# A change to a kernel

A Trainium2 kernel in raw Bass for eight cores. Each change is traced through the code before it is run; then its result is given, and at the end why.

## The inputs

From the reference program:

~~~python
kernel_name = 'mk_adj_resnorm_d1_adj_256_c655f7'
_drawn_inputs = setup_inputs
def setup_inputs(seed: int = 0):
    np.random.seed(seed)
    _w = jnp.asarray
    def _rec_inputs():
        import jax
        import jax.numpy as jnp
        _gk = jax.random.key(seed)
        x = -0.0005207 + 1.001 * jax.random.normal(jax.random.fold_in(_gk, 1), (8, 2048, 256), jnp.float32)
        _a = jax.random.bernoulli(jax.random.fold_in(_gk, 2), 0.015625, (8, 2048, 2048))
        _a = jnp.logical_or(_a, jnp.swapaxes(_a, -1, -2))
        _a = jnp.logical_or(_a, jnp.eye(2048, dtype=bool))
        adj = _a.astype(jnp.int32)
        return x, adj
    x, adj = _rec_inputs()
    def _L0_gnn_setup():
        import jax, jax.numpy as jnp
        import numpy as np
        NEG_INF = -1000000000.0
        LRELU_ALPHA = 0.2
        key = jax.random.key(seed)
        k1, k2, k3, k4, k5 = jax.random.split(key, 5)
        B, N, Din, H, F = (8, 1024, 256, 4, 64)
        X = jax.random.normal(k1, (B, N, Din), dtype=jnp.float32)
        A = jax.random.randint(k2, (B, N, N), 0, 2).astype(jnp.int32)
        W = jax.random.normal(k3, (Din, H * F), dtype=jnp.float32) * np.sqrt(2.0 / (Din + H * F))
        a_src = jax.random.normal(k4, (H, F), dtype=jnp.float32) * np.sqrt(2.0 / (1 + F))
        a_dst = jax.random.normal(k5, (H, F), dtype=jnp.float32) * np.sqrt(2.0 / (1 + F))
        return {'X': X, 'A': A, 'W': W, 'a_src': a_src, 'a_dst': a_dst}
    _L0_gnn_all = _L0_gnn_setup()
    _L0_gnn_in = {k: v for k, v in _L0_gnn_all.items() if k in ('W', 'a_src', 'a_dst', )}
    del _L0_gnn_all
    return {
        "x": x,
        "adj": adj,
        "L0_gnn_W": _L0_gnn_in["W"],
        "L0_gnn_a_src": _L0_gnn_in["a_src"],
        "L0_gnn_a_dst": _L0_gnn_in["a_dst"],
    }
def setup_inputs(seed=0):
    import zlib
    import numpy as np
    out = dict(_drawn_inputs(seed))
    spreads = {}
    factors = {}
    for name, (base, spread) in spreads.items():
        noise = np.random.default_rng([zlib.crc32(name.encode()), seed]).standard_normal(out[name].shape)
        drawn = base * np.exp(spread * noise) if base else spread * noise
        out[name] = jnp.asarray(drawn.astype(out[name].dtype))
    for name, factor in factors.items():
        out[name] = (out[name] * factor).astype(out[name].dtype)
    return out
~~~

## The kernel

This version passes the check below. Parts that the changes do not touch are left out, as marked.

~~~python
import numpy as np
import concourse.bass as bass
from concourse import mybir
from contextlib import ExitStack
F32, F16 = mybir.dt.float32, mybir.dt.float16
# ... lines 6 to 12 stand in the diff
    P = 128
    DC = D // P
    NJ = N // P
    HALF = N // 2
    NI = HALF // P
    NU = 2 * H
    CJ = 4
    NCH = NJ // CJ
    M = NU * NCH
    C = F + 1
    V = 2 * C
    NBANKS = 8
    SLOTS = 4
    UNIT_BANKS = 2 * NI // SLOTS
    FIRST_AUX = 6
# ... lines 28 to 33 stand in the diff
    SBR = 3
    SLOPE = 0.2
    ONE = 8
    ONES = ONE * 0x01010101
    BIG = float(2.0 ** 100)
# ... lines 39 to 42 left out
    H1 = 2
    P1 = SD + H1 * F
# ... lines 45 to 51 stand in the diff
    x_tiles = x.rearrange("(t p) d -> p t d", p=P)
    out_tiles = out.rearrange("(t p) d -> p t d", p=P)
    adj_tiles = adjT.rearrange("(t p) i -> t p i", p=P)
    ctx = ExitStack()
    with ctx:
        def sb(name, shape, dt):
            return ctx.enter_context(nc.sbuf_tensor(name, shape, dt))
        def pb(name, shape, dt):
            return ctx.enter_context(nc.psum_tensor(name, shape, dt))
        def sem(name):
            return ctx.enter_context(nc.semaphore(name))
        adj_in = sb("adj_in", [P, ARING, HALF], I32)
        adj_code = sb("adj_code", [P, 2, NJ, HALF], U8)
        sign = sb("sign", [P, SRING, CJ, HALF], U8)
        pos = sb("pos", [P, RING, CJ, HALF], U8)
        neg = sb("neg", [P, RING, CJ, HALF], U8)
        s_bc = sb("s_bc", [P, SBR, HALF], F32)
        xT_sb = sb("xT_sb", [P, DC, N], F32)
        w_aug = sb("w_aug", [P, DC, SD + D], F32)
        wh = sb("wh", [P, H, NJ, C], F32)
# ... lines 72 to 78 stand in the diff
        top_row = sb("top_row", [H, 1], F32)
        top_diag = sb("top_diag", [H, H], F32)
        squares = sb("squares", [P, H + NX], F32)
        x_square = sb("x_square", [P, 1], F32)
        w_square = sb("w_square", [P, H], F32)
        w_top = sb("w_top", [P, H], F32)
        w_inv = sb("w_inv", [P, H], F32)
# ... lines 86 to 88 left out
        edge_n = sb("edge_n", [P, 2, H, NJ], F32)
        lift = sb("lift", [P, H, NJ], F32)
        x_mean = sb("x_mean", [P, 2, DC], F32)
        fold = sb("fold", [P, H, C], F32)
        ones = sb("ones", [P, P], F32)
# ... lines 94 to 97 left out
        id32 = sb("id32", [P, P], F32)
# ... lines 99 to 102 left out
        expo = sb("expo", [P, 2, NI, F], F32)
# ... lines 104 to 107 left out
        half_power = sb("half_power", [P, H], F32)
        rstd = sb("rstd", [P, NJ], F32)
# ... lines 110 to 116 stand in the diff
        x_sum = expo[:, :, :, :].rearrange("p a t f -> p (a t f)").rearrange("p (c n) -> p c n", c=DC)
        res = xT_sb[:, :, :].rearrange("p c n -> p (c n)").rearrange("p (t d) -> p t d", d=D)
# ... lines 119 to 130 stand in the diff
            first = it % SLOTS * C
            return banks[:, bank_of(u, it, g), first:first + C]
        def bank_sums(u, lo, hi, g):
            return banks[:, bank_of(u, lo, g), 0:(hi - lo) * C].rearrange("p (t c) -> p t c", c=C)
        def unit_sums(u, g):
            first = bank_of(u, 0, g)
# ... lines 137 to 148 stand in the diff
        res_loaded = [sem(f"res_loaded{i}") for i in range(2)]
        out_stored = sem("out_stored")
        consts_made = sem("consts_made")
# ... lines 152 to 158 stand in the diff
        sd_kept = sem("sd_kept")
        wh1_kept = sem("wh1_kept")
# ... lines 161 to 164 left out
        xsum_steps = sem("xsum_steps")
        tops_made = sem("tops_made")
# ... lines 167 to 169 left out
        factor_steps = sem("factor_steps")
        squares_made = sem("squares_made")
        squares_shared = sem("squares_shared")
        square_steps = sem("square_steps")
        w_top_made = sem("w_top_made")
        w_inv_steps = sem("w_inv_steps")
        xmean_steps = sem("xmean_steps")
        exps_made = sem("exps_made")
        mean_made = sem("mean_made")
        fold_made = sem("fold_made")
# ... lines 180 to 189 stand in the diff
        pos_made = sem("pos_made")
        neg_made = sem("neg_made")
# ... lines 192 to 201 left out
        out_by_scalar = sem("out_by_scalar")
        shift_made = sem("shift_made")
# ... lines 204 to 238 stand in the diff
            def load_adj(n):
                if n >= ARING:
                    sp.wait_ge(adj_coded, n - ARING + 1)
                half, t = n // NJ, n % NJ
                sp.dma_start(adj_in[:, n % ARING, :], adj_tiles[t, :, half * HALF:(half + 1) * HALF]
                             ).then_inc(adj_loaded[n % ARING], 16)
            def load_s(u):
                half, h = of_unit(u)
                if u >= SBR:
                    sp.wait_ge(scalar_signs, NCH * (u - SBR + 1))
                    sp.wait_ge(vector_signs, vsigns(NCH * (u - SBR + 1) - 1))
                sp.dma_start(s_bc[:, u % SBR, :],
                             s_rows[h:h + 1, half * HALF:(half + 1) * HALF].to_broadcast([P, HALF])
                             ).then_inc(s_loaded[u % SBR], 16)
            def load_res(half):
                sp.dma_start(res[:, half * NI:(half + 1) * NI, :], x_tiles[:, half * NI:(half + 1) * NI, :]
# ... lines 255 to 278 stand in the diff
            load_res(0)
            for n in range(NJ, NJ + ARING):
                load_adj(n)
# ... lines 282 to 291 left out
            for t in range(0, NI, 2):
                sp.wait_ge(out_made, t + 2)
                sp.dma_start(out_tiles[:, t:t + 2, :], res[:, t:t + 2, :]).then_inc(out_stored, 16)
            for g, (lo, hi) in enumerate(END):
                sp.wait_ge(out_by_scalar, min(hi, END_SCALAR))
                if hi > END_SCALAR:
                    sp.wait_ge(out_made, NI + hi - END_SCALAR)
                sp.dma_start(out_tiles[:, NI + lo:NI + hi, :], res[:, NI + lo:NI + hi, :]).then_inc(out_stored, 16)
# ... lines 300 to 333 stand in the diff
            pool.memset(one_row[:, :], 1.0).then_inc(consts_made, 1)
            pool.memset(zeros[:, :], 0.0).then_inc(consts_made, 1)
# ... lines 336 to 357 stand in the diff
        @block.scalar
        def _(act):
            def keep_proj1(b):
                n = min(PB, NJ - PB * b)
                src = acc[:, b, 0:n * P1].rearrange("p (t c) -> p t c", c=P1)
                act.wait_ge(proj1_made, b + 1)
                act.activation(sd[:, :, PB * b:PB * b + n], src[:, :, 0:SD].rearrange("p t c -> p c t"), ACT.Copy
                               ).then_inc(sd_kept, 1)
                act.activation(wh[:, 0:H1, PB * b:PB * b + n, 0:F],
                               src[:, :, SD:P1].rearrange("p t (h f) -> p h t f", f=F), ACT.Copy).then_inc(wh1_kept, 1)
            def keep_sbc(i):
                act.wait_ge(sbc_made, i + 1)
                act.activation(s_bc[:, 0, i * 512:(i + 1) * 512], s_spread[:, i, :], ACT.Copy).then_inc(sbc_kept, 1)
            def keep_proj2(r):
                act.wait_ge(proj2_made, r + 1)
                act.activation(wh[:, H1:H, 2 * r:2 * r + 2, 0:F],
                               aux[:, (r + 1) % 2, 0:2 * P2].rearrange("p (t h f) -> p h t f", t=2, f=F), ACT.Copy
                               ).then_inc(wh_kept, 1)
            def signs(m, lo=0, hi=CJ):
                u, c = m // NCH, m % NCH
# ... lines 378 to 384 stand in the diff
                    act.wait_ge(pos_made, m - SRING + 1)
                    act.wait_ge(neg_made, m - SRING + 1)
                for i in range(lo, min(hi, ON_SCALAR[m])):
                    a = act.activation(sign[:, m % SRING, i, :].bitcast(F8), s_bc[:, u % SBR, :], ACT.Relu,
# ... lines 389 to 405 stand in the diff
            def square(i, src, scale):
                n = src.shape[-1]
                if i:
                    act.wait_ge(squares_made, i)
# ... lines 410 to 454 stand in the diff
                signs(m)
                if u < H - 1 and c >= 2:
# ... lines 457 to 459 left out
                if m == NCH:
# ... lines 461 to 463 left out
            def end_exp(g):
                lo, hi = END[g]
                act.wait_ge(heads_made, U + 1 + g)
                act.activation(expo[:, U % 2, lo:hi, :], head[:, U % 2, lo:hi, :], ACT.Exp).then_inc(elu_exp, 1)
# ... lines 468 to 477 left out
        def _(dve):
            def code(n):
                half, t = n // NJ, n % NJ
                dve.wait_ge(adj_loaded[n % ARING], 16 * (n // ARING + 1))
                dve.tensor_scalar(adj_code[:, half, t, :], adj_in[:, n % ARING, :], 0.0, float(ONE),
                                   ALU.is_gt, ALU.mult).then_inc(adj_coded, 1)
            def signs(m):
                u, c = m // NCH, m % NCH
                h = u % H
                if ON_SCALAR[m] == CJ:
                    return
                if m == 0:
                    dve.wait_ge(sbc_kept, 2)
                elif u:
                    dve.wait_ge(s_loaded[u % SBR], 16 * (u // SBR + (u % SBR != 0)))
                if m >= SRING:
                    dve.wait_ge(pos_made, m - SRING + 1)
                    dve.wait_ge(neg_made, m - SRING + 1)
                for i in range(ON_SCALAR[m], CJ):
                    dve.tensor_scalar(sign[:, m % SRING, i, :], s_bc[:, u % SBR, :],
                                      neg_d[:, h, CJ * c + i:CJ * c + i + 1], float(ONE), ALU.is_gt, ALU.mult
                                      ).then_inc(vector_signs, 1)
            def pos_mask(m):
                half, c = m // NCH // H, m % NCH
                dve.wait_ge(adj_coded, NJ * half + CJ * (c + 1))
                dve.wait_ge(scalar_signs, m + 1)
                if vsigns(m):
                    dve.wait_ge(vector_signs, vsigns(m))
                if m >= RING:
                    dve.wait_ge(sums_added, NI * (m - RING + 1))
                dve.tensor_tensor(words(pos[:, m % RING, :, :]), words(sign[:, m % SRING, :, :]),
                                  words(adj_code[:, half, CJ * c:CJ * (c + 1), :]), ALU.bitwise_and
                                  ).then_inc(pos_made, 1)
            def neg_mask(m):
                half, c = m // NCH // H, m % NCH
# ... lines 513 to 540 stand in the diff
                dve.wait_ge(sums_added, NI * NCH * (u + 1))
                if u == 0:
                    dve.wait_ge(fold_added, 1)
                    dve.wait_ge(exps_made, 3)
                dve.tensor_tensor(by_bank(row[:, u % 2, :, :]), unit_sums(u, 0),
                                  by_bank(lift[:, h, half * NI:(half + 1) * NI].unsqueeze(2).to_broadcast([P, NI, C])),
                                  ALU.mult).then_inc(sums_lifted, 1)
            def join_sums(u):
                dve.wait_ge(sums_lifted, u + 1)
                dve.tensor_tensor(by_bank(row[:, u % 2, :, :]), by_bank(row[:, u % 2, :, :]), unit_sums(u, 1),
                                  ALU.add).then_inc(rows_made, 1)
            def make_recip(u):
                dve.wait_ge(rows_made, u + 1)
                dve.reciprocal(recip[:, u % 2, :], row[:, u % 2, :, F]).then_inc(recip_steps, 1)
# ... lines 555 to 564 left out
            def res_of(u):
                half, h = of_unit(u)
                return res[:, half * NI:(half + 1) * NI, h * F:(h + 1) * F]
            def add_exp(u):
                dve.wait_ge(res_loaded[u // H], 16)
                dve.wait_ge(elu_exp, u + 1)
                dve.scalar_tensor_tensor(res_of(u), expo[:, u % 2, :, :], 1.0, res_of(u), ALU.min, ALU.add
                                         ).then_inc(elu_steps, 1)
            def add_head(u):
# ... lines 574 to 651 stand in the diff
            signs(NCH)
            dve.wait_ge(mean_made, 1)
            dve.tensor_tensor(fold[:, :, 0:F], aux[:, 1, 0:D].rearrange("p (h f) -> p h f", f=F),
                              w_inv[:, :].unsqueeze(2).to_broadcast([P, H, F]), ALU.mult).then_inc(fold_made, 1)
            dve.wait_ge(fold_made, 2)
            for i in range(3):
# ... lines 658 to 660 left out
                dve.tensor_scalar(fold_part[:, i, :, :], rest, 1.0, None, ALU.mult).then_inc(fold_split, 1)
# ... lines 662 to 666 left out
            def norm_stats(t, part=None):
                cols = slice(0, D) if part is None else (slice(0, EARLY), slice(EARLY, D))[part]
                dve.bn_stats(stats[:, t % NI, part or 0, :], res[:, t, cols]).then_inc(norm_steps, 1)
# ... lines 670 to 674 left out
            def norm_out(t):
                dve.tensor_scalar(res[:, t, :], res[:, t, :], moments[:, t, 0:1], rstd[:, t:t + 1],
                                  ALU.subtract, ALU.mult).then_inc(out_made, 1)
# ... lines 678 to 680 left out
            for m in range(NCH, M):
# ... lines 682 to 719 left out
                if m in (NCH * (H + 2), NCH * (H + 2) + 1):
                    part = m - NCH * (H + 2)
# ... lines 722 to 726 left out
            def end_lift(g):
                lo, hi = END[g]
                dve.wait_ge(sums_added, NI * (M - 1) + hi)
                dve.tensor_tensor(row[:, U % 2, lo:hi, :], bank_sums(U, lo, hi, 0),
                                  lift[:, H - 1, NI + lo:NI + hi].unsqueeze(2).to_broadcast([P, hi - lo, C]),
                                  ALU.mult).then_inc(sums_lifted, 1)
            def end_join(g):
                lo, hi = END[g]
                dve.wait_ge(sums_lifted, U + g + 1)
                dve.tensor_tensor(row[:, U % 2, lo:hi, :], row[:, U % 2, lo:hi, :], bank_sums(U, lo, hi, 1),
                                  ALU.add).then_inc(rows_made, 1)
            def end_recip(g):
                rows = slice(*END[g])
                dve.wait_ge(rows_made, U + g + 1)
                dve.reciprocal(recip[:, U % 2, rows], row[:, U % 2, rows, F]).then_inc(recip_steps, 1)
# ... lines 742 to 746 left out
            def end_head(g):
                rows = slice(*END[g])
                dve.wait_ge(recip_steps, 2 * U + 2 * g + 2)
                dve.tensor_tensor(head[:, U % 2, rows, :], row[:, U % 2, rows, 0:F],
                                  recip_w[:, U % 2, rows].unsqueeze(2).to_broadcast([P, END[g][1] - END[g][0], F]),
                                  ALU.mult).then_inc(heads_made, 1)
            def end_rows(g):
                return res[:, NI + END[g][0]:NI + END[g][1], (H - 1) * F:D]
            def end_add_exp(g):
                dve.wait_ge(elu_exp, U + g + 1)
                dve.scalar_tensor_tensor(end_rows(g), expo[:, U % 2, slice(*END[g]), :], 1.0, end_rows(g),
                                         ALU.min, ALU.add).then_inc(elu_steps, 1)
            def end_add_head(g):
                dve.wait_ge(elu_steps, 2 * U + 2 * g + 1)
                dve.scalar_tensor_tensor(end_rows(g), head[:, U % 2, slice(*END[g]), :], 0.0, end_rows(g),
                                         ALU.max, ALU.add).then_inc(elu_steps, 1)
# ... lines 763 to 779 left out
            def end_shift(g):
                lo, hi = END[g]
                dve.wait_ge(rstd_made, 2 + g)
                dve.scalar_tensor_tensor(shift[:, lo:hi], moments[:, NI + lo:NI + hi, 0], -1.0, rstd[:, NI + lo:NI + hi],
                                         ALU.mult, ALU.mult).then_inc(shift_made, 1)
# ... lines 785 to 816 left out
        def _(pe):
            def project1(t):
                for c in range(DC):
                    m = pe.matmul(p1_of(t), xT_sb[:, c, t * P:(t + 1) * P], w_aug[:, c, 0:P1],
                                  start=(c == 0), stop=(c == DC - 1))
# ... lines 822 to 831 stand in the diff
                    pe.wait_ge(wh_kept, r - 1)
                for k in range(2):
                    t = 2 * r + k
                    for c in range(DC):
                        m = pe.matmul(aux[:, (r + 1) % 2, k * P2:(k + 1) * P2], xT_sb[:, c, t * P:(t + 1) * P],
                                      w_aug[:, c, P1:SD + D], start=(c == 0), stop=(c == DC - 1))
                m.then_inc(proj2_made, 1)
            def open_chunk(m):
# ... lines 840 to 849 stand in the diff
            def add_fold(u, part, start):
                for i in range(3):
                    m = pe.matmul(bank_sums(u, part * SLOTS, (part + 1) * SLOTS, 1), one_row[0:1, :],
                                  fold_part[0:1, i, u % H, :].unsqueeze(1).to_broadcast([1, SLOTS, C]),
# ... lines 854 to 864 left out
            def add_sums(m, it):
                u, c = m // NCH, m % NCH
                for g, mask in enumerate((pos, neg)):
                    for k in range(CJ):
                        j = CJ * c + k
                        for lo in (0, C):
                            i = pe.matmul(slot_of(u, it, g), mask[:, m % RING, k, it * P:(it + 1) * P].bitcast(F8),
                                          val_rows[:, u % H, g, j, lo:lo + C], start=False, stop=False,
                                          skip_group_check=True)
                i.then_inc(sums_added, 1)
            def chunk(m):
                u, c = m // NCH, m % NCH
                if c == 0:
                    open_unit(u)
# ... lines 879 to 917 stand in the diff
            for c in range(DC):
                i = pe.matmul(aux[:, 1, 0:D], x_mean[:, 1, c:c + 1].to_broadcast([P, P]), w_aug[:, c, SD:SD + D],
                              start=(c == 0), stop=(c == DC - 1))
            i.then_inc(mean_made, 1)
            chunk(3)
# ... lines 923 to 929 left out
    args = [nc.dram_tensor("xT", (d, n), F32, kind="ExternalInput").ap(),
            nc.dram_tensor("x", (n, d), F32, kind="ExternalInput").ap(),
            nc.dram_tensor("adjT", (n, n), I32, kind="ExternalInput").ap(),
            nc.dram_tensor("w", (d, h * f), F32, kind="ExternalInput").ap(),
            nc.dram_tensor("a_src", (h, f), F32, kind="ExternalInput").ap(),
            nc.dram_tensor("a_dst", (h, f), F32, kind="ExternalInput").ap(),
# ... lines 936 to 951 left out
~~~

## The check

Each version is built for the chip and then run in the instruction-level simulator with its race detector on. The run must end, and the outputs must be finite and agree with the reference within bounds. A version can fail by a data race, a semaphore race, a deadlock, NaN or inf, wrong values, a read of memory that it has not written, or a refusal by the build. The simulator fills memory that was never written with NaN and refuses most reads of bytes that still belong to an earlier tile.

## Change 1, to the kernel above

~~~diff
--- before.py
+++ after.py
@@ -6,7 +6,7 @@
 F8, I32, U8, BF16 = mybir.dt.float8e4, mybir.dt.int32, mybir.dt.uint8, mybir.dt.bfloat16
 ALU, ACT, AX = mybir.AluOpType, mybir.ActivationFunctionType, mybir.AxisListType
 NCORES = 8
-ON_SCALAR = ((1, 4, 4, 3) + (4, 4, 4, 4) + (4, 4, 4, 3) + (4, 3, 4, 3) + (4, 3, 4, 3) * 4)
+ON_SCALAR = ((2, 3, 4, 4) + (4, 4, 4, 4) + (4, 4, 4, 3) + (4, 3, 4, 3) + (4, 3, 4, 3) * 4)
 def gat_resnorm(nc, xT, x, adjT, w, a_src, a_dst, out):
     D, N = xT.shape
     H, F = a_src.shape
@@ -28,6 +28,8 @@
     SD = 2 * H
     XB = 512
     NX = N // XB
+    XLOADS = 2
+    XL = N // XLOADS
     RING = 5
     SRING = 3
     ARING = 6
@@ -45,7 +47,7 @@
     P2 = (H - H1) * F
     PB = 512 // P1
     NB1 = -(-NJ // PB)
-    WARM = 11
+    WARM = (6, 8)
     NR2 = NJ // 2
     XSMALL = 2.0 ** -12
     s_rows = nc.dram_tensor("s_rows", (H, N), F32).ap()
@@ -72,7 +74,7 @@
         sd = sb("sd", [P, SD, NJ], F32)
         sT = sb("sT", [H * NJ, P], F32)
         val_rows = sb("val_rows", [P, H, 2, NJ, V], F16)
-        scaled = sb("scaled", [P, 4, NJ // 2, C], F32)
+        scaled = sb("scaled", [P, 2, NJ, C], F32)
         neg_d = sb("neg_d", [P, H, NJ], F32)
         big_d = sb("big_d", [P, H, NJ], F32)
         top = sb("top", [P, H], F32)
@@ -110,7 +112,7 @@
         shift = sb("shift", [P, NI], F32)
         pre_n = neg[:, RING - 1, :, :].rearrange("p k n -> p (k n)").bitcast(F32)
         pre_p = pos[:, RING - 1, :, :].rearrange("p k n -> p (k n)").bitcast(F32)
-        a_bc = pre_n[:, 0:2 * D].rearrange("p (i d) -> p i d", i=2)
+        a_row = pre_n[0:1, 0:2 * D]
         a_prod = pre_p[:, 0:DC * 2 * D].rearrange("p (c i d) -> p c i d", c=DC, i=2)
         warm = sign[:, SRING - 1, 0, :].bitcast(F16)
         squared = head[:, :, :, :].rearrange("p a t f -> p (a t f)").rearrange("p (c n) -> p c n", c=DC)
@@ -119,12 +121,14 @@
         banks = pb("banks", [P, NBANKS, 512], F32)
         acc = banks[:, 0:FIRST_AUX, :]
         aux = banks[:, FIRST_AUX:NBANKS, :]
+        a_spread = aux[:, 1, 0:2 * D].rearrange("p (i d) -> p i d", i=2)
+        s_spread = aux[:, 0:HALF // 512, :]
         last1 = (NJ - PB * (NB1 - 1)) * P1
-        top_turned = acc[0:H, NB1 - 1, last1:last1 + P]
-        D_spread = acc[:, NB1 - 1, last1 + P:last1 + P + H]
-        s_spread = acc[:, 0:HALF // 512, :]
-        squares_spread = aux[:, 0, 0:H + NX]
-        sT_turned = aux[0:H * NJ, 0, 0:P]
+        after1 = acc[:, NB1 - 1, last1:512]
+        top_turned = after1[0:H, 0:P]
+        sT_turned = after1[0:H * NJ, P:2 * P]
+        D_spread = after1[:, 2 * P:2 * P + H]
+        squares_spread = after1[:, 2 * P + H:2 * P + 2 * H + NX]
         def bank_of(u, it, g):
             return UNIT_BANKS * (u % 2) + 2 * g + it // SLOTS
         def slot_of(u, it, g):
@@ -137,12 +141,12 @@
             return banks[:, first:first + 2, 0:SLOTS * C].rearrange("p b (t c) -> p b t c", c=C)
         def by_bank(t):
             return t.rearrange("p (b t) c -> p b t c", t=SLOTS)
-        def tiles_of(part):
-            return slice(part * NJ // 2, (part + 1) * NJ // 2)
         def p1_of(t):
             return acc[:, t // PB, (t % PB) * P1:(t % PB + 1) * P1]
         w_loaded = sem("w_loaded")
-        xT_loaded = [sem(f"xT_loaded{i}") for i in range(NX)]
+        a_loaded = sem("a_loaded")
+        a_shared = sem("a_shared")
+        xT_loaded = [sem(f"xT_loaded{i}") for i in range(XLOADS)]
         adj_loaded = [sem(f"adj_loaded{i}") for i in range(ARING)]
         s_stored = sem("s_stored")
         s_loaded = [sem(f"s_loaded{i}") for i in range(SBR)]
@@ -152,7 +156,6 @@
         ident_made = sem("ident_made")
         warm_made = sem("warm_made")
         waug_steps = sem("waug_steps")
-        waug_by_pool = sem("waug_by_pool")
         proj1_made = sem("proj1_made")
         sbc_made = sem("sbc_made")
         sbc_kept = sem("sbc_kept")
@@ -180,10 +183,8 @@
         d_flipped = sem("d_flipped")
         big_made = sem("big_made")
         scaled_by_vector = sem("scaled_by_vector")
-        scaled_by_pool = sem("scaled_by_pool")
         highs_by_scalar = sem("highs_by_scalar")
         lows_by_vector = sem("lows_by_vector")
-        lows_by_pool = sem("lows_by_pool")
         adj_coded = sem("adj_coded")
         scalar_signs = sem("scalar_signs")
         vector_signs = sem("vector_signs")
@@ -204,35 +205,20 @@
         var_made = sem("var_made")
         rstd_made = sem("rstd_made")
         out_made = sem("out_made")
-        VPIECES = 4
-        VECTOR_PIECES = 1
-        SCALAR_HIGHS = VPIECES
         END = [(t, t + SLOTS) for t in range(0, NI, SLOTS)]
         END_SCALAR = NI - 3
         NFACTOR = 5
-        XWIDTHS = [XB >> (i + 1) for i in range(3)]
-        NXSUM = NX - 1 + len(XWIDTHS)
+        FIRST = ((0, CJ), (CJ, NJ))
         def vsigns(m):
             return sum(CJ - ON_SCALAR[i] for i in range(m + 1))
-        def wait_values(eng, h, part):
-            eng.wait_ge(lows_by_vector, VECTOR_PIECES + 2 * h)
-            if h == 0:
-                eng.wait_ge(lows_by_pool, 2 * (part + 1) - VECTOR_PIECES)
-        def place_of(n):
-            return n % 2 + (2 if n >= VECTOR_PIECES else 0)
-        def head_values(h, g):
-            return val_rows[:, h, g, :, :]
-        def head_scaled(g):
-            return scaled[:, 2 * g:2 * g + 2, :, :].rearrange("p a t c -> p (a t) c")
-        def piece(n):
-            return n // VPIECES, n % VPIECES // 2, n % 2
+        def values_by(h, g):
+            return 2 * h + g + 3
+        def wait_values(eng, h, c):
+            eng.wait_ge(lows_by_vector, values_by(h, 1) if h or c else 2)
         def of_unit(u):
             return u // H, u % H
         def words(t):
             return t.rearrange("p k n -> p (k n)").bitcast(I32)
-        def weigh(eng, c):
-            return eng.tensor_tensor(a_prod[:, c, :, :], a_bc[:, :, :],
-                                     w_aug[:, c, SD:SD + D].unsqueeze(1).to_broadcast([P, 2, D]), ALU.mult)
         block = ctx.enter_context(nc.Block())
         @block.sync
         def _(sp):
@@ -255,24 +241,22 @@
                              ).then_inc(res_loaded[half], 16)
             sp.dma_start(w_aug[:, :, SD:SD + D], w.rearrange("(c p) d -> p c d", p=P)).then_inc(w_loaded, 16)
             for i, a in enumerate((a_src, a_dst)):
-                sp.dma_start(a_bc[:, i, :], a.rearrange("(o h) f -> o (h f)", o=1).to_broadcast([P, D])
-                             ).then_inc(w_loaded, 16)
-            for b in range(NX):
-                sp.dma_start(xT_sb[:, :, b * XB:(b + 1) * XB],
-                             xT[:, b * XB:(b + 1) * XB].rearrange("(c p) n -> p c n", p=P)
+                sp.dma_start(a_row[:, i * D:(i + 1) * D], a.rearrange("(o h) f -> o (h f)", o=1)).then_inc(a_loaded, 16)
+            for b in range(XLOADS):
+                sp.dma_start(xT_sb[:, :, b * XL:(b + 1) * XL],
+                             xT[:, b * XL:(b + 1) * XL].rearrange("(c p) n -> p c n", p=P)
                              ).then_inc(xT_loaded[b], 16)
-                if b == 1:
-                    load_adj(0)
-            for n in range(1, 7):
+            for n in range(8):
                 load_adj(n)
             sp.wait_ge(sT_kept, 1)
             sp.dma_start(s_rows.rearrange("h (t p) -> (h t) p", p=P), sT[:, :]).then_inc(s_stored, 16)
-            load_adj(7)
+            load_adj(8)
+            load_adj(9)
             sp.wait_ge(s_stored, 16)
             load_s(1)
+            for n in range(10, NJ):
+                load_adj(n)
             load_s(2)
-            for n in range(8, NJ):
-                load_adj(n)
             sp.wait_ge(proj2_made, NR2)
             sp.wait_ge(xsum_steps, NX - 1)
             sp.wait_ge(squares_made, H + NX)
@@ -300,34 +284,12 @@
             sp.wait_ge(out_stored, 16 * (NI // 2 + len(END)))
         @block.gpsimd
         def _(pool):
-            def factors_of(n):
-                h, part, g = piece(n)
-                return (wh[:, h, tiles_of(part), :],
-                        edge_n[:, g, h, tiles_of(part)].unsqueeze(2).to_broadcast([P, NJ // 2, C]))
-            def scale_values(n):
-                if n == VECTOR_PIECES:
-                    pool.wait_ge(factor_steps, NFACTOR)
-                    pool.wait_ge(w_inv_steps, 2)
-                if n - VECTOR_PIECES >= 2:
-                    pool.wait_ge(lows_by_pool, n - VECTOR_PIECES - 1)
-                pool.tensor_tensor(scaled[:, place_of(n), :, :], *factors_of(n), ALU.mult).then_inc(scaled_by_pool, 1)
-            def low_values(n):
-                h, part, g = piece(n)
-                pool.wait_ge(highs_by_scalar, n + 1)
-                pool.tensor_tensor(val_rows[:, h, g, tiles_of(part), C:V], scaled[:, place_of(n), :, :],
-                                   val_rows[:, h, g, tiles_of(part), 0:C], ALU.subtract).then_inc(lows_by_pool, 1)
-            def make_values(lo, hi):
-                scale_values(lo)
-                for n in range(lo, hi):
-                    if n + 1 < hi:
-                        scale_values(n + 1)
-                    low_values(n)
             def norm_rstd(i, t, n):
                 pool.wait_ge(var_made, i + 1)
                 pool.tensor_tensor(rstd[:, t:t + n], var_eps[:, t:t + n], minus_half[:, 0:n], ALU.pow
                                    ).then_inc(rstd_made, 1)
+            pool.memset(ones[:, :], 1.0).then_inc(consts_made, 1)
             pool.memset(id32[:, :], 0.0).then_inc(consts_made, 1)
-            pool.memset(ones[:, :], 1.0).then_inc(consts_made, 1)
             pool.memset(fold[:, :, F:C], TINY).then_inc(fold_made, 1)
             pool.memset(minus_half[:, :], -0.5).then_inc(consts_made, 1)
             pool.memset(half_power[:, :], 0.5).then_inc(consts_made, 1)
@@ -336,22 +298,16 @@
             pool.wait_ge(consts_made, 6)
             pool.affine_select(out=id32[:, :], in_=id32[:, :], compare_op=ALU.not_equal, fill=1.0, base=0,
                                pattern=[[-1, P]], channel_multiplier=1).then_inc(ident_made, 1)
-            pool.wait_ge(w_loaded, 16 * 3)
-            weigh(pool, DC - 1).then_inc(waug_by_pool, 1)
             pool.wait_ge(xT_loaded[0], 16)
             for b in range(1, NX):
-                pool.wait_ge(xT_loaded[b], 16)
+                if b * XB == XL:
+                    pool.wait_ge(xT_loaded[1], 16)
                 if b >= 2:
                     pool.wait_ge(xsum_steps, b - 1)
                 pool.tensor_tensor(x_sum[:, :, :], xT_sb[:, :, 0:XB] if b == 1 else x_sum[:, :, :],
                                    xT_sb[:, :, b * XB:(b + 1) * XB], ALU.add).then_inc(xsum_steps, 1)
             pool.wait_ge(square_steps, 2)
             pool.tensor_tensor(w_top[:, :], w_square[:, :], half_power[:, :], ALU.pow).then_inc(w_top_made, 1)
-            make_values(VECTOR_PIECES, VPIECES)
-            for i, n in enumerate(XWIDTHS):
-                pool.wait_ge(xsum_steps, NX - 1 + i)
-                pool.tensor_tensor(x_sum[:, :, 0:n], x_sum[:, :, 0:n], x_sum[:, :, n:2 * n], ALU.add
-                                   ).then_inc(xsum_steps, 1)
             norm_rstd(0, 0, NI)
             for g, (lo, hi) in enumerate(END):
                 norm_rstd(1 + g, NI + lo, hi - lo)
@@ -378,7 +334,7 @@
                 h = u % H
                 if u == 0 and lo == 0:
                     act.wait_ge(sbc_kept, 2)
-                    act.wait_ge(big_made, 1)
+                    act.wait_ge(big_made, 1 if m == 0 else 2)
                 elif c == 0:
                     act.wait_ge(s_loaded[u % SBR], 16 * (u // SBR + (u % SBR != 0)))
                 if m >= SRING:
@@ -389,17 +345,13 @@
                                        bias=big_d[:, h, CJ * c + i:CJ * c + i + 1], scale=BIG, saturate=False)
                 if hi >= ON_SCALAR[m]:
                     a.then_inc(scalar_signs, 1)
-            def high_values(n):
-                h, part, g = piece(n)
-                if n < VECTOR_PIECES:
-                    act.wait_ge(scaled_by_vector, n + 1)
-                else:
-                    act.wait_ge(scaled_by_pool, n - VECTOR_PIECES + 1)
-                act.activation(val_rows[:, h, g, tiles_of(part), 0:C], scaled[:, place_of(n), :, :], ACT.Copy
-                               ).then_inc(highs_by_scalar, 1)
+            def first_highs(i, g):
+                act.wait_ge(scaled_by_vector, 2 * i + g + 1)
+                t = slice(*FIRST[i])
+                act.activation(val_rows[:, 0, g, t, 0:C], scaled[:, g, t, :], ACT.Copy).then_inc(highs_by_scalar, 1)
             def head_highs(h, g):
-                act.wait_ge(scaled_by_vector, VECTOR_PIECES + 2 * (h - 1) + g + 1)
-                act.activation(head_values(h, g)[:, :, 0:C], head_scaled(g), ACT.Copy).then_inc(highs_by_scalar, 1)
+                act.wait_ge(scaled_by_vector, values_by(h, g))
+                act.activation(val_rows[:, h, g, :, 0:C], scaled[:, g, :, :], ACT.Copy).then_inc(highs_by_scalar, 1)
             def head_exp(u):
                 act.wait_ge(heads_made, u + 1)
                 act.activation(expo[:, u % 2, :, :], head[:, u % 2, :, :], ACT.Exp).then_inc(elu_exp, 1)
@@ -410,45 +362,50 @@
                 act.activation(squared[:, :, 0:n], src, ACT.Square, scale=scale, accum_out=squares[:, i:i + 1]
                                ).then_inc(squares_made, 1)
             def square_x(b):
-                act.wait_ge(xT_loaded[b], 16)
+                act.wait_ge(xT_loaded[b * XB // XL], 16)
                 square(H + b, xT_sb[:, :, b * XB:(b + 1) * XB], XSMALL)
-            act.wait_ge(w_loaded, 16 * 3)
+            def keep_big(i, lo, hi):
+                act.wait_ge(sd_kept, -(-hi // PB))
+                act.activation(big_d[:, :, lo:hi], sd[:, H:SD, lo:hi], ACT.Copy, scale=BIG).then_inc(big_made, 1)
+            act.wait_ge(w_loaded, 16)
             for h in range(H):
                 square(h, w_aug[:, :, SD + h * F:SD + (h + 1) * F], 1 / XSMALL)
-            for b in range(NX - 1):
-                square_x(b)
+            square_x(0)
+            square_x(1)
             keep_proj1(0)
             keep_proj1(1)
-            square_x(NX - 1)
+            keep_big(0, 0, 2 * PB)
+            square_x(2)
+            square_x(3)
+            keep_sbc(0)
+            keep_sbc(1)
+            signs(0)
             for b in range(2, NB1):
                 keep_proj1(b)
+            keep_big(1, 2 * PB, NJ)
             act.wait_ge(sT_made, 1)
             act.activation(sT[:, :], sT_turned, ACT.Copy).then_inc(sT_kept, 1)
-            act.wait_ge(sd_kept, NB1)
-            act.activation(big_d[:, :, :], sd[:, H:SD, :], ACT.Copy, scale=BIG).then_inc(big_made, 1)
-            keep_proj2(0)
+            signs(1, 0, 1)
             act.wait_ge(factor_steps, 1)
             act.activation(edge[:, 0, :, :], shifted[:, :, :], ACT.Exp).then_inc(exps_made, 1)
             act.activation(edge[:, 1, :, :], shifted[:, :, :], ACT.Exp, scale=SLOPE).then_inc(exps_made, 1)
-            keep_sbc(0)
-            keep_sbc(1)
-            signs(0)
-            high_values(0)
+            keep_proj2(0)
+            signs(1, 1, 2)
+            first_highs(0, 0)
+            first_highs(0, 1)
             keep_proj2(1)
-            high_values(1)
+            signs(1, 2, CJ)
             keep_proj2(2)
-            signs(1)
+            first_highs(1, 0)
+            first_highs(1, 1)
+            signs(2)
             keep_proj2(3)
-            high_values(2)
-            high_values(3)
             keep_proj2(4)
-            signs(2)
-            keep_proj2(5)
-            signs(3)
-            keep_proj2(6)
-            keep_proj2(7)
             act.wait_ge(factor_steps, 3)
             act.activation(lift[:, :, :], above[:, 1, :, :], ACT.Exp, scale=1 - SLOPE).then_inc(exps_made, 1)
+            signs(3)
+            for r in range(5, NR2):
+                keep_proj2(r)
             head_highs(1, 0)
             for m in range(NCH, M):
                 u, c = m // NCH, m % NCH
@@ -513,28 +470,26 @@
                 dve.scalar_tensor_tensor(words(neg[:, m % RING, :, :]), words(sign[:, m % SRING, :, :]), ONES,
                                          words(adj_code[:, half, CJ * c:CJ * (c + 1), :]),
                                          ALU.bitwise_xor, ALU.bitwise_and).then_inc(neg_made, 1)
-            def scale_values():
-                h, part, g = piece(0)
-                dve.tensor_tensor(scaled[:, place_of(0), :, :], wh[:, h, tiles_of(part), :],
-                                  edge_n[:, g, h, tiles_of(part)].unsqueeze(2).to_broadcast([P, NJ // 2, C]),
+            def first_scale(i, g):
+                t = slice(*FIRST[i])
+                dve.tensor_tensor(scaled[:, g, t, :], wh[:, 0, t, :],
+                                  edge_n[:, g, 0, t].unsqueeze(2).to_broadcast([P, FIRST[i][1] - FIRST[i][0], C]),
                                   ALU.mult).then_inc(scaled_by_vector, 1)
-            def low_values():
-                h, part, g = piece(0)
-                dve.wait_ge(highs_by_scalar, 1)
-                dve.tensor_tensor(val_rows[:, h, g, tiles_of(part), C:V], scaled[:, place_of(0), :, :],
-                                  val_rows[:, h, g, tiles_of(part), 0:C], ALU.subtract).then_inc(lows_by_vector, 1)
+            def first_lows(i, g):
+                t = slice(*FIRST[i])
+                dve.wait_ge(highs_by_scalar, 2 * i + g + 1)
+                dve.tensor_tensor(val_rows[:, 0, g, t, C:V], scaled[:, g, t, :], val_rows[:, 0, g, t, 0:C],
+                                  ALU.subtract).then_inc(lows_by_vector, 1)
             def head_scale(h, g):
-                if h == 1 and g == 1:
-                    dve.wait_ge(lows_by_pool, SCALAR_HIGHS - VECTOR_PIECES)
                 if h == H1 and g == 0:
                     dve.wait_ge(wh_kept, NR2)
-                dve.wait_ge(lows_by_vector, VECTOR_PIECES + (2 * (h - 2) + g + 1 if h > 1 else 0))
-                dve.tensor_tensor(head_scaled(g), wh[:, h, :, :],
+                dve.wait_ge(lows_by_vector, values_by(h - 1, g))
+                dve.tensor_tensor(scaled[:, g, :, :], wh[:, h, :, :],
                                   edge_n[:, g, h, :].unsqueeze(2).to_broadcast([P, NJ, C]), ALU.mult
                                   ).then_inc(scaled_by_vector, 1)
             def head_lows(h, g):
-                dve.wait_ge(highs_by_scalar, SCALAR_HIGHS + 2 * (h - 1) + g + 1)
-                dve.tensor_tensor(head_values(h, g)[:, :, C:V], head_scaled(g), head_values(h, g)[:, :, 0:C],
+                dve.wait_ge(highs_by_scalar, values_by(h, g))
+                dve.tensor_tensor(val_rows[:, h, g, :, C:V], scaled[:, g, :, :], val_rows[:, h, g, :, 0:C],
                                   ALU.subtract).then_inc(lows_by_vector, 1)
             def lift_sums(u):
                 half, h = of_unit(u)
@@ -574,78 +529,90 @@
                 dve.wait_ge(elu_steps, 2 * u + 1)
                 dve.scalar_tensor_tensor(res_of(u), head[:, u % 2, :, :], 0.0, res_of(u), ALU.max, ALU.add
                                          ).then_inc(elu_steps, 1)
+            def flip_d(lo, hi):
+                dve.wait_ge(sd_kept, -(-hi // PB))
+                dve.tensor_scalar(neg_d[:, :, lo:hi], sd[:, H:SD, lo:hi], -1.0, None, ALU.mult).then_inc(d_flipped, 1)
             dve.memset(warm, 0.0).then_inc(warm_made, 1)
-            dve.wait_ge(w_loaded, 16 * 3)
-            for c in range(DC - 1):
-                weigh(dve, c).then_inc(waug_steps, 1)
+            dve.wait_ge(w_loaded, 16)
+            dve.wait_ge(a_shared, 1)
             for c in range(DC):
-                if c < DC - 1:
-                    dve.wait_ge(waug_steps, c + 1)
-                else:
-                    dve.wait_ge(waug_by_pool, 1)
+                dve.tensor_tensor(a_prod[:, c, :, :], w_aug[:, c, SD:SD + D].unsqueeze(1).to_broadcast([P, 2, D]),
+                                  a_spread, ALU.mult).then_inc(waug_steps, 1)
+            for c in range(DC):
+                dve.wait_ge(waug_steps, c + 1)
                 dve.tensor_reduce(w_aug[:, c, 0:SD], a_prod[:, c, :, :].rearrange("p i (h f) -> p (i h) f", f=F),
                                   AX.X, ALU.add).then_inc(waug_steps, 1)
-            for n in range(3):
-                code(n)
-            dve.wait_ge(sd_kept, NB1)
-            dve.tensor_reduce(top[:, :], sd[:, H:SD, :], AX.X, ALU.max).then_inc(tops_made, 1)
-            dve.tensor_scalar(neg_d[:, :, :], sd[:, H:SD, :], -1.0, None, ALU.mult).then_inc(d_flipped, 1)
+            flip_d(0, 2 * PB)
+            code(0)
+            code(1)
+            dve.wait_ge(d_flipped, 1)
+            signs(0)
+            code(2)
             dve.wait_ge(squares_shared, 1)
             dve.tensor_reduce(x_square[:, :], squares_spread[:, H:H + NX], AX.X, ALU.add).then_inc(square_steps, 1)
             dve.wait_ge(square_steps, 1)
             dve.tensor_scalar(w_square[:, :], squares_spread[:, 0:H], x_square[:, 0:1], FLOOR, ALU.mult, ALU.max
                               ).then_inc(square_steps, 1)
+            code(3)
+            pos_mask(0)
+            dve.wait_ge(w_top_made, 1)
+            dve.reciprocal(w_inv[:, :], w_top[:, :]).then_inc(w_inv_steps, 1)
+            dve.tensor_scalar(wh[:, :, :, F], w_top[:, :].unsqueeze(2).to_broadcast([P, H, NJ]), 1.0, None, ALU.mult
+                              ).then_inc(w_inv_steps, 1)
+            neg_mask(0)
+            code(4)
+            dve.wait_ge(sd_kept, NB1)
+            dve.tensor_reduce(top[:, :], sd[:, H:SD, :], AX.X, ALU.max).then_inc(tops_made, 1)
+            flip_d(2 * PB, NJ)
+            code(5)
             dve.wait_ge(tops_turned, 1)
             dve.tensor_reduce(top_row[:, :], top_turned, AX.X, ALU.max).then_inc(diag_steps, 1)
             dve.wait_ge(diag_steps, 1)
             dve.wait_ge(ident_made, 1)
             dve.tensor_scalar(top_diag[:, :], id32[0:H, 0:H], top_row[:, 0:1], None, ALU.mult).then_inc(diag_steps, 1)
-            code(3)
+            code(6)
             s, d = sd[:, 0:H, :], sd[:, H:SD, :]
             D_bc = D_spread.unsqueeze(2).to_broadcast([P, H, NJ])
             dve.wait_ge(tops_shared, 1)
             dve.tensor_tensor(shifted[:, :, :], d, D_bc, ALU.subtract).then_inc(factor_steps, 1)
             dve.tensor_tensor(above[:, 0, :, :], s, D_bc, ALU.add).then_inc(factor_steps, 1)
-            dve.wait_ge(w_top_made, 1)
-            dve.reciprocal(w_inv[:, :], w_top[:, :]).then_inc(w_inv_steps, 1)
-            dve.tensor_scalar(wh[:, :, :, F], w_top[:, :].unsqueeze(2).to_broadcast([P, H, NJ]), 1.0, None, ALU.mult
-                              ).then_inc(w_inv_steps, 1)
+            dve.wait_ge(d_flipped, 2)
+            signs(1)
             dve.wait_ge(factor_steps, 2)
             dve.tensor_scalar(above[:, 1, :, :], above[:, 0, :, :], 0.0, REACH, ALU.max, ALU.min).then_inc(factor_steps, 1)
-            dve.wait_ge(exps_made, 2)
             dve.wait_ge(w_inv_steps, 2)
             for g in range(2):
+                dve.wait_ge(exps_made, g + 1)
                 dve.scalar_tensor_tensor(edge_n[:, g, :, :], edge[:, g, :, :], VSCALE,
                                          w_inv[:, :].unsqueeze(2).to_broadcast([P, H, NJ]), ALU.mult, ALU.mult
                                          ).then_inc(factor_steps, 1)
-            dve.wait_ge(factor_steps, NFACTOR)
-            scale_values()
-            dve.wait_ge(d_flipped, 1)
-            signs(0)
-            pos_mask(0)
-            low_values()
-            neg_mask(0)
-            signs(1)
-            for n in range(4, 8):
+            dve.wait_ge(wh1_kept, NB1)
+            for g in range(2):
+                dve.wait_ge(factor_steps, NFACTOR - 1 + g)
+                first_scale(0, g)
+            code(7)
+            first_lows(0, 0)
+            first_lows(0, 1)
+            first_scale(1, 0)
+            pos_mask(1)
+            first_scale(1, 1)
+            neg_mask(1)
+            first_lows(1, 0)
+            code(8)
+            first_lows(1, 1)
+            for n in range(9, 12):
                 code(n)
-            pos_mask(1)
-            neg_mask(1)
-            for n in range(8, 11):
-                code(n)
-            signs(2)
-            code(11)
             pos_mask(2)
             head_scale(1, 0)
             neg_mask(2)
             head_scale(1, 1)
             for n in range(12, 15):
                 code(n)
-            dve.wait_ge(xsum_steps, NXSUM)
-            dve.tensor_reduce(x_mean[:, 0, :], x_sum[:, :, 0:XWIDTHS[-1]], AX.X, ALU.add).then_inc(xmean_steps, 1)
-            signs(3)
+            dve.wait_ge(xsum_steps, NX - 1)
+            dve.tensor_reduce(x_mean[:, 0, :], x_sum[:, :, :], AX.X, ALU.add).then_inc(xmean_steps, 1)
+            code(NJ - 1)
             dve.wait_ge(xmean_steps, 1)
             dve.tensor_scalar(x_mean[:, 1, :], x_mean[:, 0, :], TINY / N, None, ALU.mult).then_inc(xmean_steps, 1)
-            code(NJ - 1)
             pos_mask(3)
             neg_mask(3)
             head_lows(1, 0)
@@ -822,10 +789,9 @@
                 if t % PB == PB - 1 or t == NJ - 1:
                     m.then_inc(proj1_made, 1)
             def spread_s(i):
-                for k in range(512 // P):
-                    t = i * 512 // P + k
-                    m = pe.matmul(s_spread[:, i, k * P:(k + 1) * P], id32[0:NJ, t:t + 1].to_broadcast([NJ, P]),
-                                  sT[0:NJ, :], start=True, stop=True)
+                for c in range(DC):
+                    m = pe.matmul(s_spread[:, i, :], w_aug[:, c, 0:1].to_broadcast([P, P]),
+                                  xT_sb[:, c, i * 512:(i + 1) * 512], start=(c == 0), stop=(c == DC - 1))
                 m.then_inc(sbc_made, 1)
             def project2(r):
                 if r >= 2:
@@ -840,10 +806,8 @@
                 u, c = m // NCH, m % NCH
                 pe.wait_ge(pos_made, m + 1)
                 pe.wait_ge(neg_made, m + 1)
-                if c == 0:
-                    wait_values(pe, u % H, 0)
-                if c == NCH // 2:
-                    wait_values(pe, u % H, 1)
+                if c < 2:
+                    wait_values(pe, u % H, c)
             def clear(u, b):
                 pe.matmul(banks[:, UNIT_BANKS * (u % 2) + b, 0:SLOTS * C], zeros[:, 0:P], zeros[:, :],
                           start=True, stop=False, skip_group_check=True)
@@ -879,39 +843,48 @@
                 open_chunk(m)
                 for it in range(NI):
                     add_sums(m, it)
+            def warm_up(n):
+                for i in range(n):
+                    pe.matmul(aux[:, 0, :], warm[:, 0:P], warm, start=True, stop=True)
             pe.wait_ge(warm_made, 1)
-            for i in range(WARM):
-                pe.matmul(aux[:, 0, :], warm[:, 0:P], warm, start=True, stop=True)
-            pe.wait_ge(waug_steps, 2 * DC - 1)
-            for t in range(NJ):
-                if t % (XB // P) == 0:
-                    pe.wait_ge(xT_loaded[t * P // XB], 16)
+            warm_up(WARM[0])
+            pe.wait_ge(consts_made, 1)
+            pe.wait_ge(a_loaded, 32)
+            pe.matmul(aux[:, 1, 0:2 * D], ones[0:1, :], a_row, start=True, stop=True).then_inc(a_shared, 1)
+            warm_up(WARM[1])
+            pe.wait_ge(waug_steps, 2 * DC)
+            pe.wait_ge(xT_loaded[0], 16)
+            for t in range(NJ // 2):
                 project1(t)
+            for i in range(HALF // 512):
+                spread_s(i)
             pe.wait_ge(squares_made, H + NX)
+            pe.matmul(squares_spread, ones[:, :], squares[:, :], start=True, stop=True).then_inc(squares_shared, 1)
+            pe.wait_ge(xT_loaded[1], 16)
+            for t in range(NJ // 2, NJ):
+                project1(t)
+            pe.wait_ge(sbc_kept, HALF // 512)
+            project2(0)
             pe.wait_ge(consts_made, 6)
-            pe.matmul(squares_spread, ones[:, :], squares[:, :], start=True, stop=True).then_inc(squares_shared, 1)
-            project2(0)
             pe.wait_ge(ident_made, 1)
             pe.wait_ge(tops_made, 1)
             pe.wait_ge(wh1_kept, NB1)
             pe.transpose(top_turned, top[:, :], id32[:, :]).then_inc(tops_turned, 1)
             pe.wait_ge(sd_kept, NB1)
-            pe.wait_ge(square_steps, 2)
             pe.transpose(sT_turned, sd[:, 0:H, :].rearrange("p h t -> p (h t)"), id32[:, :]).then_inc(sT_made, 1)
             pe.wait_ge(diag_steps, 2)
             pe.matmul(D_spread, ones[0:H, :], top_diag[:, :], start=True, stop=True).then_inc(tops_shared, 1)
+            project2(1)
+            project2(2)
+            pe.wait_ge(factor_steps, 2)
             pe.wait_ge(sT_kept, 1)
-            for i in range(HALF // 512):
-                spread_s(i)
-            for r in range(1, 5):
-                project2(r)
-            pe.wait_ge(factor_steps, 2)
-            pe.wait_ge(sbc_kept, HALF // 512)
             chunk(0)
+            project2(3)
+            project2(4)
+            chunk(1)
             project2(5)
-            chunk(1)
-            for r in range(6, NR2):
-                project2(r)
+            project2(6)
+            project2(7)
             chunk(2)
             pe.wait_ge(wh_kept, NR2)
             pe.wait_ge(xmean_steps, 2)
~~~

### Trace

1. Hunks in diff order.
- `ON_SCALAR` row 0 becomes (2,3,4,4).
- `XLOADS`, `XL`: xT arrives in 2 loads of 1024 columns.
- `WARM` is split (6, 8).
- `scaled` becomes [P,2,NJ,C], the same bytes.
- `a_bc` becomes `a_row`, one partition of neg slot 4.
- PSUM views move: `a_spread` to aux 1; `s_spread` to aux 0 and 1; `top_turned`, `sT_turned`, `D_spread`, `squares_spread` all into `after1`.
- Semaphores `a_loaded`, `a_shared` are new; the Pool value semaphores go.
- SP reorders its loads.
- Pool loses weighing, value scaling and the x_sum folds.
- ACT splits `big_d`, moves signs earlier and adds `first_highs`.
- DVE adds `flip_d`, `first_scale`, `first_lows` and reorders.
- PE spreads a and s by matmul and moves the squares matmul between the two projection halves.

2. Sign counts. vsigns(0)=2 and vsigns(1)=3. DVE `signs(0)` uses j=2,3, covered by `flip_d(0, 6)` and `dve.wait_ge(d_flipped, 1)`. `signs(1)` uses j=7, covered by `d_flipped` 2. ACT m=1 uses j=4..6; its lo=0 part waits `big_made` 2. `scalar_signs` rises only in the part with hi=4, once. The counts agree.

3. Spreading a. `ones` is the first Pool memset and PE waits `consts_made` 1. Both row DMAs raise `a_loaded`, and PE waits 32, the full count. The output is 512 fp32 columns, one bank. The eight later warm matmuls go to aux 0 while DVE reads aux 1, so they use different banks. The product takes one PSUM operand and one SBUF operand, which VectorE allows. `a_prod` is in pos slot 4, first reused by m=4. This closes.

4. `spread_s`: `w_aug[:, c, 0:1]` is head 0's source column, held by `waug_steps` 4. xT columns 0..1023 are held by `xT_loaded[0]`. Banks 6 and 7 are free, because DVE has finished `a_spread` by `waug_steps` 4. `project2(0)` waits `sbc_kept` 2 before overwriting bank 7. Closed.

5. Could it deadlock? PE waits `squares_made` 8; ACT reaches `square_x(3)` after `keep_proj1(1)`, which needs tiles 0..5, issued earlier. DVE `code(7)` needs load 7, whose SP wait is `adj_coded` 2, met by `code(1)`. Loads 8 and 9 sit behind `sT_kept`, which ACT gives before DVE needs them. `first_highs(1,*)` follows `keep_proj2(2)`, whose `project2(2)` precedes `chunk(0)`. `keep_proj2(3)` and (4) follow `signs(2)` and need `chunk(0)`, which needs only lows 2 and the chunk 0 masks. No cycle appears.

6. Values. Lows rise (0,0), (0,1), (1,0), (1,1), giving 1..4. `values_by(0,0)`=3 and `values_by(0,1)`=4, so `head_scale(1, g)` overwrites `scaled[:, g]` only after its low parts. PE waits lows 2 for chunk 0 and 4 for chunk 1. `x_mean` now reduces all 512 columns after `xsum_steps` 3, the same total sum. Closed.

7. The auxiliary views. P1=136, PB=3, NB1=6, last1=136. `after1` is bank 5, columns 136..511, 376 wide. Inside it the views sit at 0..127, 128..255, 256..259 and 260..267. They fit with no byte overlap, but all share bank 5 with tile 15's projection (t // PB = 5).

8. Does anything order the squares read against tile 15? PE issues `pe.matmul(squares_spread, ...).then_inc(squares_shared, 1)`, then waits only `xT_loaded[1]`, then runs `project1(8)` to `project1(15)`. Tile 15 writes bank 5, columns 0..135. DVE, after `dve.wait_ge(squares_shared, 1)`, reads columns 396..403 of that bank in two reads, up to `square_steps` 2. PE does not wait `square_steps`: the old `pe.wait_ge(square_steps, 2)` before the `sT_turned` transpose is deleted, and it would have come after tile 15 anyway. The Trainium skill's PSUM page says that a TensorE write and a VectorE access to one bank and quadrant at once is a collision even at disjoint columns. Both cover all 128 partitions. Nothing orders them.

9. Is ACT's read of bank 5 also loose? `keep_proj1(5)` waits `proj1_made` 6 only, so it may meet DVE's second squares read in the same bank. No wait separates these either.

10. `top_turned` next. PE does `pe.transpose(top_turned, ...).then_inc(tops_turned, 1)`, waits `sd_kept` NB1, then transposes into `sT_turned`. DVE made `top` only after its own `dve.wait_ge(sd_kept, NB1)`, so that PE wait is already satisfied once `tops_made` has risen. DVE's read of `top_turned` waits only `tops_turned`, which the first transpose raises. The second transpose writes bank 5, partitions 0..63, while DVE may read partitions 0..3 of the same bank: quadrant 0 on both sides. In the old version `sT_turned` stood in bank 6, apart from this read.

11. `D_spread`. PE waits `diag_steps` 2, which orders it after DVE's `top_turned` read. ACT's copy of `sT_turned` waits `sT_made` and raises `sT_kept`, which PE waits only before `chunk(0)`, after `D_spread` is written. ACT's read of bank 5 and that PE write are unordered too. DVE's reads of `D_spread` also meet ACT's copy without a wait.

12. Unit 0 sums use banks 0..3. `chunk(0)` follows `factor_steps` 2 and `wh1_kept` 6, so those banks are drained. The written-bits cause no harm in bank 5, since each group there completes before the next start and cleared bits leave the data.

13. Weighing. The values, counts and queue order hold. The faults are the unordered same-bank accesses to bank 5, among them squares read against tile 15 first, then `top_turned` against the `sT_turned` transpose, then `sT_turned` against `D_spread`. The bytes are disjoint, so a detector that looked at bytes alone would let it through; one that works by bank stops at the first of these. The forecast is a data race of the PSUM bank kind.

Verdict before the run: it fails with a data race (chance of passing: 27 in 100).

### Result

The version failed with a data race.

~~~text
PsumBankConflict: PSUM bank conflict (core 0): PE WRITE(banks) and the earlier DVE READ(banks) both use PSUM bank 5, partitions 0-31, and nothing orders them: the earlier instruction is DVE instruction #12 and engine PE is only synchronized with DVE instructions through #5.
Prior Instruction I-512 : DVE TensorReduce wait:S[squares_shared]>=1 out=[dt.float32@x_square_set:[[1, 128], [1, 1]]] in=[dt.float32@banks_set+2960:[[4096, 128], [1, 4]]] op=AluOpType.add axis=AxisListType.X  update:S[square_steps]++1
Current Instruction I-1149 :  PE Matmult out=[dt.float32@banks_set+2560:[[4096, 128], [1, 136]]] in=[dt.float32@w_aug_set:[[528, 128], [1, 136]], dt.float32@xT_sb_set+1920:[[4096, 128], [1, 128]]] start_tensor_calc=True stop_tensor_calc=False tile_size=(128, 128) tile_position=(0, 0) 
~~~

## Trying a fix

Steps 8 to 11 found this. I-512 is DVE's first squares read; I-1149, offset 2560 = 5*512, is tile 15's matmul. PE knows DVE only through #5, needing #12. Tile 15 must await `square_steps` 2; `sT_turned` needs another bank, here drained bank 4.

~~~diff
--- before.py
+++ after.py
@@ -127,5 +127,5 @@
         after1 = acc[:, NB1 - 1, last1:512]
         top_turned = after1[0:H, 0:P]
-        sT_turned = after1[0:H * NJ, P:2 * P]
+        sT_turned = acc[0:H * NJ, NB1 - 2, 0:P]
         D_spread = after1[:, 2 * P:2 * P + H]
         squares_spread = after1[:, 2 * P + H:2 * P + 2 * H + NX]
@@ -863,4 +863,6 @@
             pe.wait_ge(xT_loaded[1], 16)
             for t in range(NJ // 2, NJ):
+                if t == PB * (NB1 - 1):
+                    pe.wait_ge(square_steps, 2)
                 project1(t)
             pe.wait_ge(sbc_kept, HALF // 512)
~~~

Both squares reads now precede tile 15, and through `proj1_made` also ACT's read. Bank 4 is drained by `wh1_kept` 6, and `sT_kept` precedes `chunk(0)`; standing in bank 4 and not 5, `sT_turned` meets neither `top_turned` nor `D_spread`. The new wait needs `signs(0)` and `code(2)`, which need only tiles 0 to 5 and the s spreads, issued earlier, so no cycle arises. The likely remaining risk is a hidden fault around left-out lines, such as the opening of unit 1. Chance of passing: 77 in 100.

The patched version passed the check.

The pass confirms that the two edits together leave no reported fault; neither was tested alone, and the patched version was not run on a chip. The patch cures the fault. It gives up PE's freedom to project tile 15 while DVE still works towards `square_steps` 2. "which need only tiles 0 to 5 and the s spreads" is false: `keep_sbc(0)` follows `square_x(3)`, which needs `xT_loaded[1]`, and `code(2)` needs its adjacency load.

## Why change 1 failed

Two engines may not access one PSUM bank and quadrant without an order between them, even at disjoint columns. The Trainium skill's PSUM page gives this rule.

Before the change, the squares and `sT_turned` views stood in bank 6. The squares matmul followed all the first projections, and `square_steps` 2 and then `sT_kept` held PE before its next writes to that bank.

A chip can return wrong values. The page measured such pairs as `PSUM_COLLISION` with mostly wrong reads when the accesses overlap; whether they overlap here was not run.

The trace in hindsight. The forecast before the first run was right, and by the real cause. Step 8 decided it: "PE does not wait `square_steps`".

Step 5 says that `chunk(0)` needs only lows 2 and the chunk 0 masks, which is too narrow: PE also waits `factor_steps` 2 and `sT_kept` 1 just before it. Neither wait needs `keep_proj2(3)` or (4), so no cycle follows from them. Step 5 also rested in part on a left-out part, since `open_unit` is not printed; the patched version's pass shows no deadlock there.

The first result settles the doubt left in step 13: the checker works by bank. The further pairs of steps 9 to 11 were not reported, as the first conflict ended that run. The patched version orders the squares reads before tile 15 and takes `sT_turned` to bank 4. `top_turned` and `D_spread` stay in bank 5, the latter written after `diag_steps` 2.

To carry over. When PSUM views are moved into a bank that is used for something else, check every pair of accesses by two different engines to that bank, two reads included, by bank and quadrant and not by column. Look for a chain of waits that holds one access until the other is done.
